# A change to a kernel

A Trainium2 kernel in raw Bass. Each change is traced through the code before it is run; then its result is given, and at the end why.

## The inputs

The reference program's inputs, by name, type and shape:

~~~text
x: float32 [3327, 256]
adj: float32 [3327, 3327]
L0_gnn_W1: float32 [64, 256]
L0_gnn_W2: float32 [64, 64]
L0_gnn_W3: float32 [64, 256]
L0_gnn_U1: float32 [2, 256, 256]
L0_gnn_U2: float32 [2, 256, 256]
L0_gnn_ln_g: float32 [256]
L0_gnn_ln_b: float32 [256]
L0_ffn_gamma: float32 [256]
L0_ffn_beta: float32 [256]
L0_ffn_Wr: float32 [256, 8]
L0_ffn_br: float32 [8]
L0_ffn_W1: float32 [8, 256, 512]
L0_ffn_b1: float32 [8, 512]
L0_ffn_W2: float32 [8, 512, 256]
L0_ffn_b2: float32 [8, 256]
~~~

## The kernel

This version passes the check below. Parts that the changes do not touch are left out, as marked.

~~~python
import concourse.bass as bass
from concourse import mybir
from contextlib import ExitStack
F32 = mybir.dt.float32
I32 = mybir.dt.int32
ALU = mybir.AluOpType
AX = mybir.AxisListType
ACT = mybir.ActivationFunctionType
P = 128
N = 3327
T = -(-N // P)
NP = T * P
LAST = N - (T - 1) * P
D = 256
DK = D // P
DA = 64
TOP_P = 0.9
EPS = 1e-5
CH = 512
CHUNKS = [(c, min(CH, NP - c)) for c in range(0, NP, CH)]
G8 = 8
NC8 = T * G8
WIN0 = 32
WIN = 64
HALVINGS = 3
AIM = 0.4 * WIN
LN16 = 2.772588722239781
MAGIC = 12582912.0
HALF = T // 2
GROUPS = [(g, min(4, T - g)) for g in range(0, T, 4)]
E8 = 8
HID = 512
HC = HID // P
def run_turns(eng, turn):
    for k in range(-2, 2):
        turn(k, k % 2)
    with eng.Fori(0, T // 2 - 2) as m:
        turn(m * 2 + 2, 0)
        turn(m * 2 + 3, 1)
    for k in range(T - 2, T + 2):
        turn(k, k % 2)
def there(i):
    return not isinstance(i, int) or 0 <= i < T
def reach(eng, semaphore, value):
    if not isinstance(value, int) or value > 0:
        eng.wait_ge(semaphore, value)
def build(nc, a, out):
    ctx = ExitStack()
    with ctx:
        gnn = ctx.enter_context(ExitStack())
        def sb(name, shape, dt=F32):
            return gnn.enter_context(nc.sbuf_tensor(name, shape, dt))
        def sb2(name, shape, dt=F32):
            return ctx.enter_context(nc.sbuf_tensor(name, shape, dt))
        def pb(name, cols=512):
            return ctx.enter_context(nc.psum_tensor(name, [P, cols], F32))
        def sem(name):
            return ctx.enter_context(nc.semaphore(name))
        h_dram = nc.dram_tensor("h_dram", (P, T, D), F32, kind="Internal").ap()
        X0 = sb("X0", [P, T, D + 1])
        Xf1 = sb("Xf1", [P, T, D + 1])
        Xa1 = sb("Xa1", [P, T, D])
        QK = sb("QK", [P, NP])
# ... lines 64 to 84 left out
        wq_ps, wq_ok, xn_ok, xt_ps, xt_ok, qk_ps, qk_ok, c1 = (sem(n) for n in (
            "wq_ps", "wq_ok", "xn_ok", "xt_ps", "xt_ok", "qk_ps", "qk_ok", "c1"))
        xall = Xf1[:, :, 0:D]
        with nc.Block() as block:
            @block.sync
            def _(sp):
                sp.dma_start(xall, a["x"].rearrange("(t p) d -> p t d", p=P)).then_inc(x_in, 16)
                sp.dma_start(W1[:, :], a["W1"]).then_inc(w_in, 16)
                sp.dma_start(W2T[:, :], a["W2T"]).then_inc(w_in, 16)
                sp.dma_start(WqkT[:, :, 0:DA], a["W3T"].rearrange("(k p) n -> p k n", p=P)).then_inc(w_in, 16)
                sp.dma_start(U1T[:, :, :, :], a["U1T"].rearrange("s (k p) n -> p s k n", p=P)).then_inc(w_in, 16)
                sp.dma_start(U2T[:, :, :, :], a["U2T"].rearrange("s (k p) n -> p s k n", p=P)).then_inc(w_in, 16)
                sp.wait_ge(w_in, 80)
            @block.gpsimd
            def _(pool):
                pool.memset(ident[:, :], 0.0).then_inc(id0, 1)
                pool.wait_ge(id0, 1)
                pool.affine_select(out=ident[:, :], in_=ident[:, :], compare_op=ALU.not_equal, fill=1.0,
                                   base=0, pattern=[[-1, P]], channel_multiplier=1).then_inc(id1, 1)
            @block.vector
            def _(dve):
                dve.memset(X0[:, :, D:D + 1], 1.0)
                dve.wait_ge(x_in, 16)
                for t in range(T):
                    last = dve.bn_stats(stat[:, t, :], xall[:, t, :])
                last.then_inc(c1, 1)
                dve.wait_ge(c1, 1)
                for t in range(T):
                    last = dve.bn_aggr(mv[:, t, :], stat[:, t, :])
                last.then_inc(c1, 1)
                dve.wait_ge(c1, 2)
                dve.tensor_scalar(rstd[:, :], mv[:, :, 1], EPS, None, ALU.add).then_inc(st_ok, 1)
                dve.wait_ge(sq_ok, 1)
                dve.reciprocal(rstd[:, :], rstd[:, :]).then_inc(c1, 1)
                dve.wait_ge(wq_ps, 1)
                dve.tensor_copy(WqkT[:, :, DA:P], psM[:, 0:P].rearrange("p (k n) -> p k n", k=DK)).then_inc(wq_ok, 1)
                dve.wait_ge(c1, 3)
                for t in range(T):
                    dve.tensor_scalar(X0[:, t, 0:D], xall[:, t, :], mv[:, t, 0:1], rstd[:, t:t + 1],
                                      ALU.subtract, ALU.mult).then_inc(xn_ok, 1)
                dve.wait_ge(xn_ok, T)
                dve.memset(Xf1[:, :, D:D + 1], 1.0)
            @block.scalar
            def _(act):
                act.wait_ge(st_ok, 1)
                act.activation(rstd[:, :], rstd[:, :], ACT.Sqrt).then_inc(sq_ok, 1)
                for t in range(T):
                    act.wait_ge(xt_ps, t + 1)
                    if t >= 1:
                        act.wait_ge(qk_ps, t)
                    act.copy(xT[:, 0:DK, :], psT[t % 2][:, 0:D].rearrange("p (k n) -> p k n", k=DK)).then_inc(xt_ok, 1)
                    act.wait_ge(qk_ps, t + 1)
                    act.copy(QK[:, t * P:(t + 1) * P], psL[t % 2][:, 0:P]).then_inc(qk_ok, 1)
            @block.tensor
            def _(pe):
                pe.wait_ge(w_in, 80)
                for k in range(DK):
                    last = pe.matmul(psM[:, k * DA:(k + 1) * DA], W1[:, k * P:(k + 1) * P], W2T[:, :],
                                     start=True, stop=True)
                last.then_inc(wq_ps, 1)
                pe.wait_ge(id1, 1)
                pe.wait_ge(wq_ok, 1)
                for t in range(T):
                    pe.wait_ge(xn_ok, t + 1)
                    if t >= 2:
                        pe.wait_ge(xt_ok, t - 1)
                    for k in range(DK):
                        last = pe.transpose(psT[t % 2][:, k * P:(k + 1) * P], X0[:, t, k * P:(k + 1) * P], ident[:, :])
                    last.then_inc(xt_ps, 1)
                    pe.wait_ge(xt_ok, t + 1)
                    if t >= 2:
                        pe.wait_ge(qk_ok, t - 1)
                    for k in range(DK):
                        last = pe.matmul(psL[t % 2][:, 0:P], WqkT[:, k, :], xT[:, k, :], start=(k == 0), stop=(k == DK - 1))
                    last.then_inc(qk_ps, 1)
        L = sb("L", [P, NP])
        E = sb("E", [P, 2, NP])
        M = sb("M", [P, NP])
        adj = sb("adj", [P, 2, HALF, P])
        AT = sb("AT", [P, 2, 4, P])
        CL = sb("CL", [P, 2, NC8])
        CE = sb("CE", [P, 2, NC8])
        U = sb("U", [P, WIN])
        cum = sb("cum", [P, WIN])
        wv = sb("wv", [P, WIN])
        ones = sb("ones", [P, WIN])
        nm = sb("nm", [P, 2])
        S = sb("S", [P, 2])
        st = sb("st", [P, 4])
        new = sb("new", [P, 4])
        und = sb("und", [P, 4], I32)
        hiF = sb("hiF", [P, 2])
        tF = sb("tF", [P, 2])
# ... lines 178 to 187 left out
        hx = sb("hx", [P, 2, D])
        def step(s):
            Xf, Xa = (X0, X0) if s == 0 else (Xf1, Xa1)
            qk = QK if s == 0 else QKn
            adj_in = [sem(f"adj_in{h}_{s}") for h in range(2)]
            hx_in = [sem(f"hx_in{h}_{s}") for h in range(2)]
            (adj_used, qw_ok, lg_ps, lg_ev, cl_ok, e_ok, a_ok, t_ps,
             t_ev, at_used, xw_ok, xt_ps, xt_ok, z_ps, h_ok, h_out, ce_ok, ch) = (
                sem(f"{name}_{s}") for name in (
                    "adj_used", "qw_ok", "lg_ps", "lg_ev", "cl_ok", "e_ok", "a_ok", "t_ps",
                    "t_ev", "at_used", "xw_ok", "xt_ps", "xt_ok", "z_ps", "h_ok", "h_out", "ce_ok", "ch"))
            NCH = len(CHUNKS)
            NG = len(GROUPS)
            with nc.Block() as block:
                @block.sync
                def _(sp):
                    for h in range(2):
                        sp.dma_start(adj[:, h, :, :], a["adjT"][0, :, h * HALF:(h + 1) * HALF, :]).then_inc(adj_in[h], 16)
                    with sp.Fori(1, T) as i:
                        for h in range(2):
                            free = sp.snap(i * 2 - 1 + h)
                            src = a["adjT"][bass.ds(i, 1), :, h * HALF:(h + 1) * HALF, :]
                            sp.wait_ge(adj_used, free)
                            sp.dma_start(adj[:, h, :, :], src.rearrange("a p j n -> p (a j) n")).then_inc(adj_in[h], 16)
                @block.gpsimd
                def _(pool):
                    def put(i, p):
                        dst = h_dram[:, bass.ds(i, 1), :]
                        pool.wait_ge(h_ok, i + 1)
                        pool.dma_start(dst, hb[:, p:p + 1, :]).then_inc(h_out, 16)
                    if s == 0:
                        with pool.Fori(0, T // 2) as m:
                            put(m * 2, 0)
                            put(m * 2 + 1, 1)
                    else:
                        for p in range(2):
                            pool.dma_start(hx[:, p:p + 1, :], h_dram[:, p:p + 1, :]).then_inc(hx_in[p], 16)
                        with pool.Fori(0, T // 2 - 1) as m:
                            for p in range(2):
                                put(m * 2 + p, p)
                                pool.dma_start(hx[:, p:p + 1, :], h_dram[:, bass.ds(m * 2 + 2 + p, 1), :]).then_inc(hx_in[p], 16)
                        put(T - 2, 0)
                        put(T - 1, 1)
                    pool.wait_ge(h_out, 16 * T)
                @block.tensor
                def _(pe):
                    def turned(i, p, g):
                        g0, n = GROUPS[g]
# ... lines 236 to 240 left out
                    def attend(i, p, between):
                        pe.wait_ge(a_ok, i + 1)
                        turned(i, p, 0)
                        for g, (g0, n) in enumerate(GROUPS):
                            if g + 1 < NG:
                                turned(i, p, g + 1)
                            if g == 1:
                                between()
                            pe.wait_ge(t_ev, i * NG + g + 1)
                            if g == 0:
                                reach(pe, xw_ok, i)
                            for y in range(n):
                                jt = g0 + y
                                last = pe.matmul(psA[:, 0:D], AT[:, (p * NG + g) % 2, y, :], Xa[:, jt, 0:D],
                                                 start=(jt == 0), stop=(jt == T - 1))
                            last.then_inc(at_used, 1)
                    def post_turn(i, p):
                        pe.wait_ge(xw_ok, i + 1)
                        reach(pe, h_ok, i)
                        for y in range(4):
                            last = pe.transpose(psM[:, y * P:(y + 1) * P], xw[:, p, y // 2, (y % 2) * P:(y % 2 + 1) * P],
                                                ident[:, :])
                        last.then_inc(xt_ps, 1)
                    def post_products(i):
                        pe.wait_ge(xt_ok, i + 1)
                        for y in range(4):
                            w = U1T if y < 2 else U2T
                            last = pe.matmul(psM[:, 0:D], xT[:, y, :], w[:, s, y % 2, :], start=(y == 0), stop=(y == 3))
                        if s == 0:
                            for k in range(DK):
                                last = pe.matmul(psM[:, D:D + P], WqkT[:, k, :], xT[:, 2 + k, :], start=(k == 0), stop=(k == 1))
                        last.then_inc(z_ps, 1)
                    def diffuse(i, p):
                        reach(pe, xw_ok, i - 1)
# ... lines 275 to 299 left out
                @block.scalar
                def _(act):
                    def candidates(i, p):
                        act.wait_ge(cl_ok, i + 1)
                        act.activation(CE[:, p, :], CL[:, p, :], ACT.Exp, bias=nm[:, p:p + 1]).then_inc(ce_ok, 1)
                    def exponentials(i, p):
                        reach(act, t_ps, (i - 1) * NG)
                        act.activation(E[:, p, 0:N], L[:, 0:N], ACT.Exp, bias=nm[:, p:p + 1],
                                       accum_out=S[:, p:p + 1]).then_inc(e_ok, 1)
                    def take_logits(i, p):
                        act.copy(qw[:, p, :], qk[DA:P, bass.ds(i * P, P)]).then_inc(qw_ok, 1)
                        if there(i - 1):
                            act.wait_ge(e_ok, i)
                        for c, (c0, w) in enumerate(CHUNKS):
                            act.wait_ge(lg_ps, i * NCH + c + 1)
                            act.copy(L[:, c0:c0 + w], psL[(p * NCH + c) % 2][:, 0:w]).then_inc(lg_ev, 1)
                    def take_turned(i, p, g):
                        g0, n = GROUPS[g]
                        gb = (p * NG + g) % 2
                        act.wait_ge(t_ps, i * NG + g + 1)
                        reach(act, at_used, i * NG + g - 1)
                        act.copy(AT[:, gb, 0:n, :], psT[gb][:, 0:n * P].rearrange("p (y n) -> p y n", y=n)).then_inc(t_ev, 1)
                    def take_rows(i):
                        act.wait_ge(xt_ps, i + 1)
                        reach(act, z_ps, i)
                        act.copy(xT[:, :, :], psM[:, :].rearrange("p (y n) -> p y n", y=4)).then_inc(xt_ok, 1)
                    def turn(k, p):
                        if there(k - 2):
                            take_rows(k - 2)
                        if there(k - 1):
                            for g in range(NG):
                                take_turned(k - 1, 1 - p, g)
                        if there(k + 1):
                            candidates(k + 1, 1 - p)
                            exponentials(k + 1, 1 - p)
                        if there(k + 2):
                            take_logits(k + 2, p)
                    run_turns(act, turn)
                @block.vector
                def _(dve):
                    n = [0]
                    def link(ins):
                        n[0] += 1
                        ins.then_inc(ch, 1)
                        dve.wait_ge(ch, n[0])
                    def fresh():
                        dve.sem_clear(ch)
                        n[0] = 0
                    c = lambda k: sm[:, k:k + 1]
                    def largest(i, p):
                        fresh()
                        dve.wait_ge(lg_ev, (i + 1) * NCH)
                        link(dve.memset(c(15), 0.0))
                        for t in range(T):
                            w = P if t < T - 1 else LAST
                            last = dve.max(CL[:, p, t * G8:(t + 1) * G8], L[:, t * P:t * P + w])
                        link(last)
                        link(dve.tensor_reduce(c(15), CL[:, p, :], AX.X, ALU.max))
                        dve.tensor_scalar(nm[:, p:p + 1], c(15), -1.0, LN16, ALU.mult, ALU.add).then_inc(cl_ok, 1)
                    def window(C, W, TT, Fh):
                        link(dve.tensor_reduce(c(1), C[:, G8 - 1:NC8:G8], AX.X, ALU.max))
                        for r in range(W // G8):
                            link(dve.max(U[:, r * G8:(r + 1) * G8], C))
                            if r < W // G8 - 1:
                                link(dve.match_replace(C, U[:, r * G8:(r + 1) * G8], C, 0.0))
                        link(dve.tensor_tensor_scan(cum[:, 0:W], ones[:, 0:W], U[:, 0:W], Fh, ALU.mult, ALU.add))
                        link(dve.scalar_tensor_tensor(wv[:, 0:W], cum[:, 0:W], TT, U[:, 0:W], ALU.is_ge, ALU.mult))
                        dve.tensor_reduce(c(2), wv[:, 0:W], AX.X, ALU.max)
                        link(dve.tensor_tensor(c(3), U[:, W - 1:W], c(1), ALU.max))
                        dve.tensor_tensor(new[:, 3:4], c(2), c(3), ALU.is_le)
                        link(dve.tensor_tensor(new[:, 0:1], c(2), c(3), ALU.max))
                        link(dve.scalar_tensor_tensor(wv[:, 0:W], U[:, 0:W], new[:, 0:1], U[:, 0:W], ALU.is_gt, ALU.mult,
                                                      accum_out=c(4)))
                        link(dve.scalar_tensor_tensor(wv[:, 0:W], U[:, 0:W], new[:, 0:1], U[:, 0:W], ALU.is_ge, ALU.mult,
                                                      accum_out=c(5)))
                        link(dve.tensor_scalar(new[:, 1:3], sm[:, 4:6], Fh, None, ALU.add))
                    def any_row(x):
                        link(dve.tensor_scalar(fl[:, 0:1], x, 0.0, None, ALU.is_gt))
                        link(dve.transpose(flT[:, :], fl[:, :]))
                        link(dve.tensor_reduce(fr[:, :], flT[:, :], AX.X, ALU.max))
                        for q in range(4):
                            last = dve.tensor_copy(fg[0:1, q:q + 1], fr[32 * q:32 * q + 1, :])
                        link(last)
                        link(dve.tensor_reduce(open_i[:, :], fg[:, :], AX.X, ALU.max))
                    def still():
                        return dve.value_load(open_i[0:1, 0:1])
                    def bracket(TT):
                        dve.tensor_tensor(gei[:, 0:1], tF[:, 1:2], TT, ALU.is_lt)
                        dve.tensor_tensor(gei[:, 1:2], tF[:, 1:2], TT, ALU.is_lt)
                        dve.tensor_tensor(geo[:, 0:1], tF[:, 1:2], TT, ALU.is_ge)
                        link(dve.tensor_tensor(geo[:, 1:2], tF[:, 1:2], TT, ALU.is_ge))
                        dve.copy_predicated(hiF[:, :], gei[:, :], tF[:, :])
                        link(dve.copy_predicated(loF[:, :], geo[:, :], tF[:, :]))
                    def select(i, p):
                        TT = c(0)
                        fresh()
                        dve.wait_ge(e_ok, i + 1)
                        dve.tensor_scalar(loF[:, 0:1], S[:, p:p + 1], (1 - TOP_P) * 0.9 / NP, None, ALU.mult)
                        dve.tensor_scalar(loF[:, 1:2], S[:, p:p + 1], 0.95, None, ALU.mult)
                        link(dve.tensor_scalar(TT, S[:, p:p + 1], TOP_P, None, ALU.mult))
                        window(CE[:, p, :], WIN0, TT, zer[:, 0:1])
                        dve.tensor_copy(hiF[:, 0:1], new[:, 0:1])
                        dve.tensor_copy(hiF[:, 1:2], new[:, 2:3])
                        link(dve.tensor_copy(st[:, :], new[:, :]))
                        any_row(st[:, 3:4])
                        with dve.While(still):
                            fresh()
                            for _ in range(HALVINGS):
                                link(dve.tensor_scalar(c(6), hiF[:, 0:1].bitcast(I32), 0.5, None, ALU.mult))
                                link(dve.scalar_tensor_tensor(tF[:, 0:1].bitcast(I32), loF[:, 0:1].bitcast(I32), 0.5,
                                                              c(6), ALU.mult, ALU.add))
                                link(dve.scalar_tensor_tensor(M[:, :], E[:, p, :], tF[:, 0:1], E[:, p, :],
                                                              ALU.is_ge, ALU.mult, accum_out=tF[:, 1:2]))
                                bracket(TT)
                            link(dve.scalar_tensor_tensor(c(6), hiF[:, 0:1], -AIM, TT, ALU.mult, ALU.add))
                            dve.tensor_tensor(c(7), loF[:, 1:2], hiF[:, 1:2], ALU.subtract)
                            link(dve.tensor_tensor(c(6), c(6), hiF[:, 1:2], ALU.subtract))
                            link(dve.tensor_scalar(c(7), c(7), 1e-9, None, ALU.max))
                            link(dve.reciprocal(c(7), c(7)))
                            link(dve.tensor_tensor(c(6), c(6), c(7), ALU.mult))
                            link(dve.tensor_scalar(c(6), c(6), 0.0, 0.98, ALU.max, ALU.min))
                            link(dve.tensor_copy(c(8), hiF[:, 0:1].bitcast(I32)))
                            link(dve.scalar_tensor_tensor(c(7), loF[:, 0:1].bitcast(I32), 1.0, c(8), ALU.mult, ALU.subtract))
                            dve.tensor_tensor(c(9), c(6), c(7), ALU.mult)
                            link(dve.tensor_scalar(c(7), c(7), -512.0, None, ALU.is_ge))
                            link(dve.scalar_tensor_tensor(geo[:, 0:1], c(6), 0.0, c(7), ALU.is_le, ALU.max))
                            link(dve.tensor_tensor(tF[:, 0:1].bitcast(I32), c(8), c(9), ALU.add))
                            link(dve.copy_predicated(tF[:, 0:1], geo[:, 0:1], hiF[:, 0:1]))
                            link(dve.scalar_tensor_tensor(M[:, :], E[:, p, :], tF[:, 0:1], E[:, p, :],
                                                          ALU.is_lt, ALU.mult, accum_out=c(6)))
                            for t in range(T):
                                last = dve.max(CE[:, p, t * G8:(t + 1) * G8], M[:, t * P:(t + 1) * P])
                            link(dve.tensor_tensor(tF[:, 1:2], S[:, p:p + 1], c(6), ALU.subtract))
                            window(CE[:, p, :], WIN, TT, tF[:, 1:2])
                            dve.tensor_tensor(c(6), tF[:, 1:2], TT, ALU.is_ge)
                            link(dve.tensor_tensor(c(7), tF[:, 0:1], st[:, 0:1], ALU.is_ge))
                            link(dve.tensor_tensor(c(7), c(6), c(7), ALU.mult))
                            link(dve.tensor_tensor(c(7), c(7), st[:, 3:4], ALU.mult))
                            dve.tensor_copy(tS[:, 0:1], tF[:, 1:2])
                            dve.memset(tS[:, 1:2], 0.0)
                            link(dve.tensor_scalar(c(8), c(6), -1.0, 1.0, ALU.mult, ALU.add))
                            dve.tensor_scalar(geo[:, :], ones[:, 0:2], c(7), None, ALU.mult)
                            link(dve.tensor_scalar(und[:, :], ones[:, 0:4], c(8), st[:, 3:4], ALU.mult, ALU.mult))
                            link(dve.copy_predicated(st[:, 2:4], geo[:, :], tS[:, :]))
                            link(dve.copy_predicated(st[:, :], und[:, :], new[:, :]))
                            bracket(TT)
                            link(dve.copy_predicated(hiF[:, 0:1], und[:, 0:1], new[:, 0:1]))
                            link(dve.copy_predicated(hiF[:, 1:2], und[:, 0:1], new[:, 2:3]))
                            any_row(st[:, 3:4])
                        fresh()
                    def keep(i, p):
                        TT, v, Fg, Fe = c(0), st[:, 0:1], st[:, 1:2], st[:, 2:3]
                        dve.tensor_tensor(c(2), Fe, Fg, ALU.subtract)
                        dve.tensor_tensor(c(3), TT, Fg, ALU.subtract)
                        link(dve.reciprocal(c(1), v))
                        link(dve.tensor_scalar(sm[:, 2:4], sm[:, 2:4], c(1), None, ALU.mult))
                        dve.tensor_scalar(c(10), c(2), MAGIC, -MAGIC, ALU.add, ALU.add)
                        link(dve.tensor_scalar(c(4), c(3), MAGIC, -MAGIC, ALU.add, ALU.add))
                        dve.tensor_scalar(c(10), c(10), 1.0, None, ALU.max)
                        link(dve.tensor_tensor(c(5), c(3), c(4), ALU.is_gt))
                        link(dve.tensor_tensor(c(4), c(4), c(5), ALU.add))
                        link(dve.scalar_tensor_tensor(c(4), c(4), 1.0, c(10), ALU.max, ALU.min))
                        dve.tensor_tensor(c(5), c(10), c(4), ALU.subtract)
                        link(dve.scalar_tensor_tensor(c(8), c(4), v, Fg, ALU.mult, ALU.add))
                        link(dve.scalar_tensor_tensor(c(8), S[:, p:p + 1], 1e-12, c(8), ALU.mult, ALU.max))
                        link(dve.reciprocal(sinv[:, p:p + 1], c(8)))
                        any_row(c(5))
                        with dve.If(still()):
                            fresh()
                            dve.tensor_tensor(c(5), c(5), v, ALU.mult)
                            link(dve.reciprocal(c(6), c(10)))
                            link(dve.tensor_tensor(c(5), c(5), c(6), ALU.mult))
                            link(dve.tensor_scalar(M[:, :], E[:, p, :], v, c(5), ALU.is_equal, ALU.mult))
                            link(dve.scalar_tensor_tensor(E[:, p, :], E[:, p, :], v, E[:, p, :], ALU.is_ge, ALU.mult))
                            dve.tensor_tensor(E[:, p, :], E[:, p, :], M[:, :], ALU.subtract).then_inc(a_ok, 1)
                        with dve.Else():
                            dve.scalar_tensor_tensor(E[:, p, :], E[:, p, :], v, E[:, p, :],
                                                     ALU.is_ge, ALU.mult).then_inc(a_ok, 1)
                        fresh()
                    def rows(i, p):
# ... lines 480 to 484 left out
                        link(dve.tensor_scalar(xw[:, p, 0, :], xw[:, p, 0, :], rinv[:, :], None, ALU.mult))
                        dve.wait_ge(at_used, i * NG + NG)
                        dve.tensor_scalar(xw[:, p, 1, :], psA[:, 0:D], sinv[:, p:p + 1], None, ALU.mult).then_inc(xw_ok, 1)
                        if s == 0:
                            dve.wait_ge(xw_ok, i + 1)
                            dve.tensor_copy(Xf1[:, bass.ds(i, 1), 0:D], xw[:, p, 0:1, :])
                            dve.tensor_copy(Xa1[:, bass.ds(i, 1), :], xw[:, p, 1:2, :])
                    def sums(i, p):
                        if s == 0:
                            prev = X0[:, bass.ds(i, 1), 0:D].rearrange("p a d -> p (a d)")
                        else:
                            dve.wait_ge(hx_in[p], (i - p) * 8 + 16)
                            prev = hx[:, p, :]
                        reach(dve, h_out, i * 16)
                        dve.wait_ge(z_ps, i + 1)
                        if s == 0:
                            dve.tensor_copy(QKn[:, bass.ds(i * P, P)], psM[:, D:D + P])
                        dve.tensor_tensor(hb[:, p, :], psM[:, 0:D], prev, ALU.add).then_inc(h_ok, 1)
                    def turn(k, p):
                        if there(k + 1):
# ... lines 505 to 514 left out
                    dve.memset(fl[:, :], 0.0)
                    link(dve.memset(E[:, :, N:NP], 0.0))
                    run_turns(dve, turn)
        zer = sb("zer", [P, 1])
        geo = sb("geo", [P, 2], I32)
        tS = sb("tS", [P, 2])
        step(0)
        step(1)
        gnn.close()
        xr = sb2("xr", [P, T, D])
        xn = sb2("xn", [P, T, D])
        xnT = sb2("xnT", [P, DK, NP])
        W1e = sb2("W1e", [P, DK, E8, HID])
# ... lines 528 to 545 left out
        with nc.Block() as block:
            @block.sync
            def _(sp):
                sp.dma_start(xn[:, :, :], h_dram).then_inc(f_h, 16)
                sp.dma_start(xr[:, :, :], a["x"].rearrange("(t p) d -> p t d", p=P)).then_inc(f_x, 16)
                sp.dma_start(vec[:, :, :], a["vec"]).then_inc(f_v, 16)
                sp.dma_start(wr[:, :, :], a["Wr"].rearrange("(k p) e -> p k e", p=P)).then_inc(f_v, 16)
                sp.dma_start(brs[:, :], a["br"]).then_inc(f_v, 16)
                sp.dma_start(b2s[:, :], a["b2"]).then_inc(f_v, 16)
                sp.dma_start(b1T[:, :, :], a["b1T"]).then_inc(f_v, 16)
                sp.dma_start(W1e[:, :, :, :], a["W1e"]).then_inc(f_w, 16)
                sp.dma_start(W2e[:, :, :, :], a["W2e"]).then_inc(f_w, 16)
                sp.wait_ge(f_w, 32)
            @block.gpsimd
            def _(pool):
                pool.memset(idn[:, :], 0.0).then_inc(i0, 1)
                pool.wait_ge(i0, 1)
                pool.affine_select(out=idn[:, :], in_=idn[:, :], compare_op=ALU.not_equal, fill=1.0,
                                   base=0, pattern=[[-1, P]], channel_multiplier=1).then_inc(i1, 1)
            @block.vector
            def _(dve):
                n = [0]
                q = [0]
                def link(ins):
                    n[0] += 1
                    ins.then_inc(f_c, 1)
                    dve.wait_ge(f_c, n[0])
                def over_tiles(k):
                    return vec[:, k:k + 1, :].to_broadcast([P, T, D])
# ... lines 575 to 581 left out
                def rsqrt(r, var):
                    q[0] += 1
                    dve.tensor_scalar(r[:, :], var, EPS, None, ALU.add).then_inc(f_sq, 1)
                    dve.wait_ge(f_sqd, q[0])
                    link(dve.reciprocal(r[:, :], r[:, :]))
# ... lines 587 to 607 left out
                link(dve.tensor_tensor(xn[:, :, :], xn[:, :, :], over_tiles(2), ALU.mult))
                dve.tensor_tensor(xn[:, :, :], xn[:, :, :], over_tiles(3), ALU.add).then_inc(f_xn, 1)
                dve.wait_ge(f_rp, 1)
                link(dve.tensor_tensor(rl[:, :, :], banks[4][:, 0:T * E8].rearrange("p (t e) -> p t e", e=E8),
# ... lines 612 to 615 left out
                link(dve.tensor_tensor(wf[:, :, :], rl[:, :, :], top[:, :, 0:1].to_broadcast([P, T, E8]), ALU.subtract))
                dve.tensor_tensor(rl[:, :, :], rl[:, :, :], top[:, :, 1:2].to_broadcast([P, T, E8]), ALU.is_ge).then_inc(f_rl, 1)
                dve.wait_ge(f_rl, 1)
                dve.wait_ge(f_ex, 1)
# ... lines 620 to 624 left out
                for t in range(T):
                    dve.wait_ge(f_bp, t + 1)
                    dve.tensor_tensor(xr[:, t, :], banks[6 + t % 2][:, 0:D], xr[:, t, :], ALU.add).then_inc(f_be, 1)
                dve.wait_ge(f_be, T)
            @block.scalar
            def _(act):
                for k, r in enumerate((r1, r1, r2)):
                    act.wait_ge(f_sq, k + 1)
                    act.activation(r[:, :], r[:, :], ACT.Sqrt).then_inc(f_sqd, 1)
                for g in range(T // 2):
                    act.wait_ge(f_tp, g + 1)
                    act.copy(xnT[:, :, g * 2 * P:(g + 1) * 2 * P],
                             banks[g % 4][:, :].rearrange("p (k n) -> p k n", k=DK)).then_inc(f_te, 1)
                act.wait_ge(f_rl, 1)
                act.activation(wf[:, :, :], wf[:, :, :], ACT.Exp).then_inc(f_ex, 1)
                for t in range(T):
                    act.wait_ge(f_wtp, t + 1)
                    act.copy(wT[:, t, :], banks[5][0:E8, (t % 4) * P:(t % 4 + 1) * P]).then_inc(f_wte, 1)
            @block.tensor
            def _(pe):
                pe.wait_ge(i1, 1)
                pe.wait_ge(f_xn, 1)
                for g in range(T // 2):
                    if g >= 4:
                        pe.wait_ge(f_te, g - 3)
                    for k in range(DK):
                        for u in range(2):
                            last = pe.transpose(banks[g % 4][:, (k * 2 + u) * P:(k * 2 + u + 1) * P],
                                                xn[:, 2 * g + u, k * P:(k + 1) * P], idn[:, :])
                    last.then_inc(f_tp, 1)
                for t in range(T):
                    pe.wait_ge(f_te, t // 2 + 1)
                    for k in range(DK):
                        last = pe.matmul(banks[4][:, t * E8:(t + 1) * E8], xnT[:, k, t * P:(t + 1) * P], wr[:, k, :],
                                         start=(k == 0), stop=(k == DK - 1))
                last.then_inc(f_rp, 1)
                pe.wait_ge(f_wf, 1)
                for t in range(T):
                    if t >= 4:
                        pe.wait_ge(f_wte, t - 3)
                    pe.transpose(banks[5][0:E8, (t % 4) * P:(t % 4 + 1) * P], wf[:, t, :], idn[:, :]).then_inc(f_wtp, 1)
                    pe.wait_ge(f_wte, t + 1)
                    if t >= 2:
                        pe.wait_ge(f_be, t - 1)
                    pe.matmul(banks[6 + t % 2][:, 0:D], wT[:, t, :], b2s[:, :], start=True, stop=True).then_inc(f_bp, 1)
        G = sb2("G", [P, 2, HC, 2 * P])
# ... lines 671 to 673 left out
        (h_psd, g_ok, y_psd, y_ok, ob_ok, o_done0, xc) = (sem(f"g_{k}") for k in range(7))
        NB = T // 2
        with nc.Block() as block:
            @block.tensor
            def _(pe):
                def up(m, e):
                    k8 = m * E8 + e
                    if not (isinstance(m, int) and e < 2):
                        pe.wait_ge(g_ok, k8 - 1)
                    for c in range(HC):
                        for k in range(DK):
                            last = pe.matmul(banks[2 * (e % 2) + c // 2][:, (c % 2) * 2 * P:(c % 2 + 1) * 2 * P],
                                             W1e[:, k, e, c * P:(c + 1) * P], xnT[:, k, bass.ds(m * 2 * P, 2 * P)],
                                             start=(k == 0), stop=(k == DK - 1))
                    last.then_inc(h_psd, 1)
                def down(m, e):
                    k8 = m * E8 + e
                    pe.wait_ge(g_ok, k8 + 1)
                    if not (isinstance(m, int) and e < 2):
                        pe.wait_ge(y_ok, k8 - 1)
                    for u in range(2):
                        for c in range(HC):
                            last = pe.matmul(banks[4 + e % 2][:, u * D:(u + 1) * D], G[:, e % 2, c, u * P:(u + 1) * P],
                                             W2e[:, c, e, :], start=(c == 0), stop=(c == HC - 1))
                    last.then_inc(y_psd, 1)
                def pair(m):
                    up(m, 0)
                    for e in range(E8):
                        if e + 1 < E8:
                            up(m, e + 1)
                        down(m, e)
                pair(0)
                with pe.Fori(1, NB) as m:
                    pair(m)
            @block.scalar
            def _(act):
                def pair(m):
                    for e in range(E8):
                        k8 = m * E8 + e
                        act.wait_ge(h_psd, k8 + 1)
                        if not (isinstance(m, int) and e < 2):
                            act.wait_ge(y_psd, k8 - 1)
                        for c in range(HC):
                            last = act.activation(G[:, e % 2, c, :], banks[2 * (e % 2) + c // 2][:, (c % 2) * 2 * P:(c % 2 + 1) * 2 * P],
                                                  ACT.Gelu, bias=b1T[:, e, c:c + 1])
                        last.then_inc(g_ok, 1)
                pair(0)
                with act.Fori(1, NB) as m:
                    pair(m)
            @block.vector
            def _(dve):
                ws = wfs
                def pair(m):
                    dve.tensor_copy(ws[:, :, :], wf[:, bass.ds(m * 2, 2), :])
                    dve.tensor_copy(acc[:, :, :], xr[:, bass.ds(m * 2, 2), :]).then_inc(xc, 1)
                    dve.wait_ge(xc, m + 1)
                    for e in range(E8):
                        k8 = m * E8 + e
                        dve.wait_ge(y_psd, k8 + 1)
                        for u in range(2):
                            dst = acc[:, u, :]
                            last = dve.scalar_tensor_tensor(dst, banks[4 + e % 2][:, u * D:(u + 1) * D], ws[:, u, e:e + 1],
                                                            acc[:, u, :], ALU.mult, ALU.add)
                            if e < E8 - 1 and u == 1:
                                last.then_inc(y_ok, 1)
                        if e < E8 - 1:
                            dve.wait_ge(y_ok, k8 + 1)
                    last.then_inc(y_ok, 1)
                    dve.wait_ge(y_ok, m * E8 + E8)
                    if not (isinstance(m, int)):
                        dve.wait_ge(o_done0, m * 16)
                    dve.tensor_copy(ob[:, 0, :, :], acc[:, :, :]).then_inc(ob_ok, 1)
                    dve.wait_ge(ob_ok, m + 1)
                pair(0)
                with dve.Fori(1, NB) as m:
                    pair(m)
            @block.sync
            def _(sp):
                with sp.Fori(0, NB - 1) as m:
                    r0 = sp.snap(m * 2 * P)
                    sp.wait_ge(ob_ok, m + 1)
                    sp.dma_start(out[bass.ds(r0, 2 * P), :].rearrange("(u p) d -> p u d", u=2), ob[:, 0, :, :]).then_inc(o_done0, 16)
                sp.wait_ge(ob_ok, NB)
                sp.dma_start(out[(NB - 1) * 2 * P:(NB - 1) * 2 * P + P, :], ob[:, 0, 0, :]).then_inc(o_done0, 16)
                sp.dma_start(out[(NB - 1) * 2 * P + P:N, :], ob[0:LAST, 0, 1, :]).then_inc(o_done0, 16)
                sp.wait_ge(o_done0, 16 * (NB + 1))
_OUT = ((N, D), "float32")
def kernel(**inputs):
# ... lines 762 to 787 left out
    for k, v in lay.items():
        v = np.ascontiguousarray(v)
        arrays[f"in_{k}"] = v
        aps[k] = nc.dram_tensor(f"in_{k}", v.shape, _mybir.dt.from_np(v.dtype), kind="ExternalInput").ap()
    o = nc.dram_tensor("out_0", _OUT[0], _mybir.dt.from_np(np.dtype(_OUT[1])), kind="ExternalOutput").ap()
# ... lines 793 to 796 left out
~~~

## The check

Each version is built for the chip and then run in the instruction-level simulator with its race detector on. The run must end, and the outputs must be finite and agree with the reference within bounds. A version can fail by a data race, a semaphore race, a deadlock, NaN or inf, wrong values, a read of memory that it has not written, or a refusal by the build. The simulator fills memory that was never written with NaN and refuses most reads of bytes that still belong to an earlier tile.

## Change 1, to the kernel above

~~~diff
--- before.py
+++ after.py
@@ -23,7 +23,8 @@
 WIN0 = 32
 WIN = 64
 HALVINGS = 3
-AIM = 0.4 * WIN
+AIM = 0.3 * WIN
+TOP = 16.5
 LN16 = 2.772588722239781
 MAGIC = 12582912.0
 HALF = T // 2
@@ -192,10 +193,10 @@
             adj_in = [sem(f"adj_in{h}_{s}") for h in range(2)]
             hx_in = [sem(f"hx_in{h}_{s}") for h in range(2)]
             (adj_used, qw_ok, lg_ps, lg_ev, cl_ok, e_ok, a_ok, t_ps,
-             t_ev, at_used, xw_ok, xt_ps, xt_ok, z_ps, h_ok, h_out, ce_ok, ch) = (
+             t_ev, at_used, xw_ok, xt_ps, xt_ok, z_ps, h_ok, h_out, ce_ok, ch, g_ok, pch, probe_ok, probed, s_ok) = (
                 sem(f"{name}_{s}") for name in (
                     "adj_used", "qw_ok", "lg_ps", "lg_ev", "cl_ok", "e_ok", "a_ok", "t_ps",
-                    "t_ev", "at_used", "xw_ok", "xt_ps", "xt_ok", "z_ps", "h_ok", "h_out", "ce_ok", "ch"))
+                    "t_ev", "at_used", "xw_ok", "xt_ps", "xt_ok", "z_ps", "h_ok", "h_out", "ce_ok", "ch", "g_ok", "pch", "probe_ok", "probed", "s_ok"))
             NCH = len(CHUNKS)
             NG = len(GROUPS)
             with nc.Block() as block:
@@ -211,6 +212,57 @@
                             sp.dma_start(adj[:, h, :, :], src.rearrange("a p j n -> p (a j) n")).then_inc(adj_in[h], 16)
                 @block.gpsimd
                 def _(pool):
+                    n = [0]
+                    def link(ins):
+                        n[0] += 1
+                        ins.then_inc(pch, 1)
+                        pool.wait_ge(pch, n[0])
+                    q = lambda k: pm[:, k:k + 1]
+                    def guess(i, p):
+                        TG, LT, GE = q(0), q(1), q(2)
+                        pool.sem_clear(pch)
+                        n[0] = 0
+                        pool.wait_ge(s_ok, 1)
+                        pool.sem_clear(s_ok)
+                        pool.tensor_scalar(TG, SG[:, 0:1], TOP_P, None, ALU.mult)
+                        pool.tensor_scalar(loG[:, 1:2], SG[:, 0:1], 0.95, None, ALU.mult)
+                        pool.memset(tb[:, 0:1], TOP)
+                        pool.memset(hiG[:, 1:2], 0.0)
+                        link(pool.tensor_scalar(q(3), SG[:, 0:1], (1 - TOP_P) * 0.9 / NP, None, ALU.mult))
+                        pool.tensor_copy(hiG[:, 0:1], tb[:, 0:1].bitcast(I32))
+                        link(pool.tensor_copy(loG[:, 0:1], q(3).bitcast(I32)))
+                        for r in range(HALVINGS):
+                            link(pool.tensor_tensor(q(3), hiG[:, 0:1], loG[:, 0:1], ALU.add))
+                            pool.tensor_scalar(tG[:, 0:1], q(3), 0.5, None, ALU.mult)
+                            link(pool.tensor_scalar(tb[:, 0:1].bitcast(I32), q(3), 0.5, None, ALU.mult))
+                            pool.tensor_scalar(ntb[:, 0:1], tb[:, 0:1], -1.0, None, ALU.mult).then_inc(probe_ok, 1)
+                            pool.wait_ge(probed, 1)
+                            pool.sem_clear(probed)
+                            link(pool.tensor_scalar(q(4), pr[:, 1:2], float(N), 0.5, ALU.add, ALU.mult))
+                            link(pool.tensor_tensor(q(4), q(4), tb[:, 0:1], ALU.mult))
+                            link(pool.tensor_tensor(tG[:, 1:2], q(4), pr[:, 0:1], ALU.add))
+                            pool.tensor_scalar(LT, tG[:, 1:2], TG, None, ALU.is_lt)
+                            pool.tensor_scalar(GE, tG[:, 1:2], TG, None, ALU.is_ge)
+                            pool.tensor_tensor(dG[:, 0:2], tG[:, :], loG[:, :], ALU.subtract)
+                            link(pool.tensor_tensor(dG[:, 2:4], tG[:, :], hiG[:, :], ALU.subtract))
+                            pool.tensor_scalar(dG[:, 0:2], dG[:, 0:2], GE, None, ALU.mult)
+                            link(pool.tensor_scalar(dG[:, 2:4], dG[:, 2:4], LT, None, ALU.mult))
+                            pool.tensor_tensor(loG[:, :], loG[:, :], dG[:, 0:2], ALU.add)
+                            link(pool.tensor_tensor(hiG[:, :], hiG[:, :], dG[:, 2:4], ALU.add))
+                        link(pool.tensor_copy(tb[:, 0:1].bitcast(I32), hiG[:, 0:1]))
+                        pool.tensor_tensor(q(5), loG[:, 1:2], hiG[:, 1:2], ALU.subtract)
+                        pool.tensor_tensor(q(6), loG[:, 0:1], hiG[:, 0:1], ALU.subtract)
+                        pool.tensor_tensor(q(4), TG, hiG[:, 1:2], ALU.subtract)
+                        link(pool.tensor_scalar(q(3), tb[:, 0:1], AIM, None, ALU.mult))
+                        pool.memset(q(7), -1.0)
+                        pool.tensor_scalar(q(5), q(5), 1e-9, None, ALU.max)
+                        link(pool.tensor_tensor(q(4), q(4), q(3), ALU.subtract))
+                        link(pool.tensor_tensor(q(5), q(5), q(7), ALU.pow))
+                        link(pool.tensor_tensor(q(4), q(4), q(5), ALU.mult))
+                        link(pool.tensor_scalar(q(4), q(4), 0.0, 0.98, ALU.max, ALU.min))
+                        link(pool.tensor_tensor(q(4), q(4), q(6), ALU.mult))
+                        link(pool.tensor_tensor(q(4), q(4), hiG[:, 0:1], ALU.add))
+                        pool.tensor_copy(aimed[:, p:p + 1].bitcast(I32), q(4)).then_inc(g_ok, 1)
                     def put(i, p):
                         dst = h_dram[:, bass.ds(i, 1), :]
                         pool.wait_ge(h_ok, i + 1)
@@ -222,10 +274,19 @@
                     else:
                         for p in range(2):
                             pool.dma_start(hx[:, p:p + 1, :], h_dram[:, p:p + 1, :]).then_inc(hx_in[p], 16)
-                        with pool.Fori(0, T // 2 - 1) as m:
+                        guess(0, 0)
+                        guess(1, 1)
+                        guess(2, 0)
+                        with pool.Fori(0, T // 2 - 2) as m:
                             for p in range(2):
                                 put(m * 2 + p, p)
                                 pool.dma_start(hx[:, p:p + 1, :], h_dram[:, bass.ds(m * 2 + 2 + p, 1), :]).then_inc(hx_in[p], 16)
+                                guess(m * 2 + 3 + p, 1 - p)
+                        put(T - 4, 0)
+                        pool.dma_start(hx[:, 0:1, :], h_dram[:, T - 2:T - 1, :]).then_inc(hx_in[0], 16)
+                        guess(T - 1, 1)
+                        put(T - 3, 1)
+                        pool.dma_start(hx[:, 1:2, :], h_dram[:, T - 1:T, :]).then_inc(hx_in[1], 16)
                         put(T - 2, 0)
                         put(T - 1, 1)
                     pool.wait_ge(h_out, 16 * T)
@@ -306,6 +367,14 @@
                         reach(act, t_ps, (i - 1) * NG)
                         act.activation(E[:, p, 0:N], L[:, 0:N], ACT.Exp, bias=nm[:, p:p + 1],
                                        accum_out=S[:, p:p + 1]).then_inc(e_ok, 1)
+                    def probe(i, p):
+                        act.wait_ge(e_ok, i + 1)
+                        act.copy(SG[:, 0:1], S[:, p:p + 1]).then_inc(s_ok, 1)
+                        for r in range(HALVINGS):
+                            act.wait_ge(probe_ok, i * HALVINGS + r + 1)
+                            act.activation(QK[:, 0:N], E[:, p, 0:N], ACT.Relu, bias=ntb[:, 0:1], accum_out=pr[:, 0:1])
+                            act.activation(QK[:, 0:N], E[:, p, 0:N], ACT.Sign, bias=ntb[:, 0:1],
+                                           accum_out=pr[:, 1:2]).then_inc(probed, 1)
                     def take_logits(i, p):
                         act.copy(qw[:, p, :], qk[DA:P, bass.ds(i * P, P)]).then_inc(qw_ok, 1)
                         if there(i - 1):
@@ -330,8 +399,11 @@
                             for g in range(NG):
                                 take_turned(k - 1, 1 - p, g)
                         if there(k + 1):
-                            candidates(k + 1, 1 - p)
+                            if s == 0:
+                                candidates(k + 1, 1 - p)
                             exponentials(k + 1, 1 - p)
+                            if s == 1:
+                                probe(k + 1, 1 - p)
                         if there(k + 2):
                             take_logits(k + 2, p)
                     run_turns(act, turn)
@@ -350,11 +422,14 @@
                         fresh()
                         dve.wait_ge(lg_ev, (i + 1) * NCH)
                         link(dve.memset(c(15), 0.0))
-                        for t in range(T):
-                            w = P if t < T - 1 else LAST
-                            last = dve.max(CL[:, p, t * G8:(t + 1) * G8], L[:, t * P:t * P + w])
-                        link(last)
-                        link(dve.tensor_reduce(c(15), CL[:, p, :], AX.X, ALU.max))
+                        if s == 0:
+                            for t in range(T):
+                                w = P if t < T - 1 else LAST
+                                last = dve.max(CL[:, p, t * G8:(t + 1) * G8], L[:, t * P:t * P + w])
+                            link(last)
+                            link(dve.tensor_reduce(c(15), CL[:, p, :], AX.X, ALU.max))
+                        else:
+                            link(dve.tensor_reduce(c(15), L[:, 0:N], AX.X, ALU.max))
                         dve.tensor_scalar(nm[:, p:p + 1], c(15), -1.0, LN16, ALU.mult, ALU.add).then_inc(cl_ok, 1)
                     def window(C, W, TT, Fh):
                         link(dve.tensor_reduce(c(1), C[:, G8 - 1:NC8:G8], AX.X, ALU.max))
@@ -390,6 +465,27 @@
                         link(dve.tensor_tensor(geo[:, 1:2], tF[:, 1:2], TT, ALU.is_ge))
                         dve.copy_predicated(hiF[:, :], gei[:, :], tF[:, :])
                         link(dve.copy_predicated(loF[:, :], geo[:, :], tF[:, :]))
+                    def below(p, TT):
+                        link(dve.scalar_tensor_tensor(M[:, :], E[:, p, :], tF[:, 0:1], E[:, p, :],
+                                                      ALU.is_lt, ALU.mult, accum_out=c(6)))
+                        for t in range(T):
+                            last = dve.max(CE[:, p, t * G8:(t + 1) * G8], M[:, t * P:(t + 1) * P])
+                        link(dve.tensor_tensor(tF[:, 1:2], S[:, p:p + 1], c(6), ALU.subtract))
+                        window(CE[:, p, :], WIN, TT, tF[:, 1:2])
+                        dve.tensor_tensor(c(6), tF[:, 1:2], TT, ALU.is_ge)
+                        link(dve.tensor_tensor(c(7), tF[:, 0:1], st[:, 0:1], ALU.is_ge))
+                        link(dve.tensor_tensor(c(7), c(6), c(7), ALU.mult))
+                        link(dve.tensor_tensor(c(7), c(7), st[:, 3:4], ALU.mult))
+                        dve.tensor_copy(tS[:, 0:1], tF[:, 1:2])
+                        dve.memset(tS[:, 1:2], 0.0)
+                        link(dve.tensor_scalar(c(8), c(6), -1.0, 1.0, ALU.mult, ALU.add))
+                        dve.tensor_scalar(geo[:, :], ones[:, 0:2], c(7), None, ALU.mult)
+                        link(dve.tensor_scalar(und[:, :], ones[:, 0:4], c(8), st[:, 3:4], ALU.mult, ALU.mult))
+                        link(dve.copy_predicated(st[:, 2:4], geo[:, :], tS[:, :]))
+                        link(dve.copy_predicated(st[:, :], und[:, :], new[:, :]))
+                        bracket(TT)
+                        link(dve.copy_predicated(hiF[:, 0:1], und[:, 0:1], new[:, 0:1]))
+                        link(dve.copy_predicated(hiF[:, 1:2], und[:, 0:1], new[:, 2:3]))
                     def select(i, p):
                         TT = c(0)
                         fresh()
@@ -397,10 +493,20 @@
                         dve.tensor_scalar(loF[:, 0:1], S[:, p:p + 1], (1 - TOP_P) * 0.9 / NP, None, ALU.mult)
                         dve.tensor_scalar(loF[:, 1:2], S[:, p:p + 1], 0.95, None, ALU.mult)
                         link(dve.tensor_scalar(TT, S[:, p:p + 1], TOP_P, None, ALU.mult))
-                        window(CE[:, p, :], WIN0, TT, zer[:, 0:1])
-                        dve.tensor_copy(hiF[:, 0:1], new[:, 0:1])
-                        dve.tensor_copy(hiF[:, 1:2], new[:, 2:3])
-                        link(dve.tensor_copy(st[:, :], new[:, :]))
+                        if s == 0:
+                            window(CE[:, p, :], WIN0, TT, zer[:, 0:1])
+                            dve.tensor_copy(hiF[:, 0:1], new[:, 0:1])
+                            dve.tensor_copy(hiF[:, 1:2], new[:, 2:3])
+                            link(dve.tensor_copy(st[:, :], new[:, :]))
+                        else:
+                            dve.wait_ge(g_ok, i + 1)
+                            dve.tensor_copy(tF[:, 0:1], aimed[:, p:p + 1])
+                            dve.memset(hiF[:, 0:1], TOP)
+                            dve.memset(hiF[:, 1:2], 0.0)
+                            dve.memset(st[:, 0:1], TOP)
+                            dve.memset(st[:, 1:3], 0.0)
+                            link(dve.memset(st[:, 3:4], 1.0))
+                            below(p, TT)
                         any_row(st[:, 3:4])
                         with dve.While(still):
                             fresh()
@@ -425,26 +531,7 @@
                             link(dve.scalar_tensor_tensor(geo[:, 0:1], c(6), 0.0, c(7), ALU.is_le, ALU.max))
                             link(dve.tensor_tensor(tF[:, 0:1].bitcast(I32), c(8), c(9), ALU.add))
                             link(dve.copy_predicated(tF[:, 0:1], geo[:, 0:1], hiF[:, 0:1]))
-                            link(dve.scalar_tensor_tensor(M[:, :], E[:, p, :], tF[:, 0:1], E[:, p, :],
-                                                          ALU.is_lt, ALU.mult, accum_out=c(6)))
-                            for t in range(T):
-                                last = dve.max(CE[:, p, t * G8:(t + 1) * G8], M[:, t * P:(t + 1) * P])
-                            link(dve.tensor_tensor(tF[:, 1:2], S[:, p:p + 1], c(6), ALU.subtract))
-                            window(CE[:, p, :], WIN, TT, tF[:, 1:2])
-                            dve.tensor_tensor(c(6), tF[:, 1:2], TT, ALU.is_ge)
-                            link(dve.tensor_tensor(c(7), tF[:, 0:1], st[:, 0:1], ALU.is_ge))
-                            link(dve.tensor_tensor(c(7), c(6), c(7), ALU.mult))
-                            link(dve.tensor_tensor(c(7), c(7), st[:, 3:4], ALU.mult))
-                            dve.tensor_copy(tS[:, 0:1], tF[:, 1:2])
-                            dve.memset(tS[:, 1:2], 0.0)
-                            link(dve.tensor_scalar(c(8), c(6), -1.0, 1.0, ALU.mult, ALU.add))
-                            dve.tensor_scalar(geo[:, :], ones[:, 0:2], c(7), None, ALU.mult)
-                            link(dve.tensor_scalar(und[:, :], ones[:, 0:4], c(8), st[:, 3:4], ALU.mult, ALU.mult))
-                            link(dve.copy_predicated(st[:, 2:4], geo[:, :], tS[:, :]))
-                            link(dve.copy_predicated(st[:, :], und[:, :], new[:, :]))
-                            bracket(TT)
-                            link(dve.copy_predicated(hiF[:, 0:1], und[:, 0:1], new[:, 0:1]))
-                            link(dve.copy_predicated(hiF[:, 1:2], und[:, 0:1], new[:, 2:3]))
+                            below(p, TT)
                             any_row(st[:, 3:4])
                         fresh()
                     def keep(i, p):
@@ -518,6 +605,16 @@
         zer = sb("zer", [P, 1])
         geo = sb("geo", [P, 2], I32)
         tS = sb("tS", [P, 2])
+        pm = sb("pm", [P, 8])
+        tb = sb("tb", [P, 1])
+        loG = sb("loG", [P, 2])
+        hiG = sb("hiG", [P, 2])
+        tG = sb("tG", [P, 2])
+        dG = sb("dG", [P, 4])
+        SG = sb("SG", [P, 1])
+        ntb = sb("ntb", [P, 1])
+        pr = sb("pr", [P, 2])
+        aimed = sb("aimed", [P, 2])
         step(0)
         step(1)
         gnn.close()
~~~

### Trace

1. The hunks in order.
 - Constants: `AIM = 0.3 * WIN`, new `TOP = 16.5`.
 - Semaphores: per step, five new names, `g_ok, pch, probe_ok, probed, s_ok`.
 - Pool: new `guess`, using `pm, SG, loG, hiG, tb, tG, dG, ntb, pr, aimed`. The step 1 loop has `T // 2 - 2` trips with the last `put`s written out.
 - Scalar: new `probe`, which writes `SG`, `QK`, `pr`. In `turn`, `candidates` runs only when `s == 0` and `probe` only when `s == 1`.
 - Vector `largest`: the `dve.max` loop into `CL` runs only for `s == 0`. Step 1 reduces `L[:, 0:N]` into `c(15)`.
 - Vector `select`: the body after the aimed threshold moves to `below`. Step 1 starts from `aimed` and `TOP` in place of `window`.
 - Ten small SBUF tensors are added after `tS`.

2. Constants and space. N = 3327 gives T = 26, NP = 3328, LAST = 127, HALVINGS = 3, CHUNKS = 7 (six of 512 and one of 256), NG = 7. The new tensors hold 8+1+2+2+2+4+1+1+2+2 = 25 fp32 values per partition, 100 bytes before padding. The total cannot be formed from the printed lines and the growth is small. The five extra semaphores per step give 27 per step with the `adj_in` and `hx_in` pairs, so 54 for two steps. That count is not alarming against the 256 on the core, of which some are reserved, although the whole count is partly left out.

3. Pool trip count in step 1. `guess(0..2)` come first. The loop m = 0..10 does puts 0..21, loads hx rows 2..23 and runs guesses 3..24. At m = 0: put(0,0), load row 2, guess(3,1), put(1,1), load row 3, guess(4,0). At m = 10: puts 20 and 21, guesses 23 and 24. The tail does put(22,0), load row 24, guess(25,1), put(23,1), load row 25, put(24,0), put(25,1). That is 26 puts and 26 guesses, with slots equal to index parity. `h_out` reaches 16*26, which agrees with the final wait.

4. Could `s_ok` or `probed` be met by the wrong increment? Scalar does `act.copy(SG...).then_inc(s_ok, 1)`, then waits `probe_ok >= i*3 + 1`. Pool waits `s_ok` for 1, clears it, and only later increments `probe_ok`. The next `s_ok` increment comes after `probe_ok` reached 3i+3, hence after the clear. `probed` rises by 1 at the Sign activation; Pool waits, clears, and only then issues the next `ntb` write that raises `probe_ok`. For i = 0 the values waited for are 1, 2, 3; for i = 13, 40, 41, 42; for i = 25, 76, 77, 78. No second increment can precede a clear.

5. Could the clear of `pch` meet a pending increment? The last `link` in `guess` waits for its own count, and the instruction after it increments `g_ok` instead. Every `pch` increment is therefore waited for before the next `sem_clear(pch)`. That closes it.

6. Are the shared bytes of the probe ordered? `ntb` is rewritten only after `pool.wait_ge(probed, 1)`, when both activations are done. `pr` is read by linked instructions that finish before the next `probe_ok`. `SG` is read before the first `probe_ok` of its turn. `aimed[:, p]` is read after `dve.wait_ge(g_ok, i + 1)`. Its rewrite in guess(i+2) sits behind probe(i+2), which follows `take_turned(i, ...)` on Scalar and so `a_ok` i+1. `keep` writes E after that same `g_ok` wait, hence after the probes read E. Core-to-core hazards on Pool do not arise, since each operand stays on its own partitions.

7. Does probe dump results over live bytes? It writes `QK[:, 0:N]`, while step 1 sets `qk = QKn`, so the printed logits path reads QKn. `diffuse` is partly left out, and nothing printed reads QK in step 1.

8. Is there a cycle between Scalar and Pool? At Scalar turn k, probe(k+1) needs guess(k+1), which is behind put(k-2) and so `h_ok` k-1. That needs `take_rows(k-2)`, which Scalar does first in the same turn. The order of the Vector turn is left out, so this closes only on the printed side.

9. Which waits leave with `candidates`? Its first line is `act.wait_ge(cl_ok, i + 1)`. In the earlier version `candidates(k + 1, 1 - p)` stood directly before `exponentials(k + 1, 1 - p)`, so the wait also covered the latter. In step 1 `exponentials` keeps only `reach(act, t_ps, (i - 1) * NG)`. Yet it reads `bias=nm[:, p:p + 1]`, which Vector writes at the end of `largest` with `.then_inc(cl_ok, 1)`.
 Does another wait order that write before this read?

10. First trips of Scalar in step 1. Turn k = -2: `there(-4)`, `there(-3)` and `there(-1)` are false, and `take_logits(0, 0)` runs. It waits `lg_ps` 1..7 and raises `lg_ev` to 7. Turn k = -1: `there(-3)` and `there(-2)` are false, `there(0)` is true. `exponentials(0, 0)` calls `reach(act, t_ps, -7)`, and `reach` emits nothing for a value not above 0. The Exp activation reading `nm[:, 0:1]` therefore follows the seventh copy with no wait at all.
 Vector's `largest(0, 0)` begins `dve.wait_ge(lg_ev, 7)`, then clears c(15), reduces 3327 columns of L, and only then writes `nm[:, 0:1]`. Nothing Scalar has waited for can come after that write, since the write depends on Scalar's own seventh copy. The Scalar read and the Vector write of `nm[:, 0:1]` are unordered on every schedule.

11. Middle trip, i = 12, p = 0. `exponentials` waits only `t_ps >= 77`, which covers rows through 10. That wait does not name `largest(12)`. Any indirect order there would hang on the left-out Vector turn, but step 10 does not need it.
 The last trip, i = 25, has the same form with `t_ps >= 168`.

12. A second consequence concerns L. `take_logits(1, 1)` waits `e_ok >= 1`, formerly implying that `largest(0)` had finished reading L through `cl_ok`. Now `e_ok` 1 says only that Scalar's Exp finished. Probe(0) waits on Pool, and Pool's guess(0) waits on `s_ok` and `probed`, both raised by Scalar, and otherwise only on its own `pch`. The reads of `L[:, 0:N]` in `largest(0)` and the writes of L in `take_logits(1)` are likewise unordered. In time the probe's six long activations may hide this, but no semaphore does.

13. Would memory contents hide the fault as an unwritten read? `nm` was written in step 0, so the bytes hold old finite values. The Trainium skill's overview says the engines run in parallel and synchronize only through semaphores, and that unsynced access to the same memory is a hazard. The stale bias would also change E's scale, possibly giving wrong values, but the unordered pair is met earlier.

14. Other operands. The Pool instructions touch SBUF only, so the PSUM ban is not met. Sign and Relu write SBUF with accumulator outputs. Whether Pool takes `ALU.pow` is not stated by the Trainium skill, and a refusal there stays a small possibility. In `below`, `st` holds TOP, 0, 0, 1 before use, and CE is written in full by the 26 `dve.max` instructions before `window` reads it.

15. Weighing. The semaphore handshakes of the guess hold, and the counts agree. The fault certain on every schedule is the lost `cl_ok` wait: Scalar's `exponentials(0, 0)` in step 1 reads `nm[:, 0:1]` while `largest(0, 0)` on Vector writes it. The L overwrite comes second and wrong values behind both. The forecast is a data race on `nm`.

Verdict before the run: it fails with a data race (chance of passing: 3 in 100).

### Result

The version failed with a data race.

~~~text
RaceCondition: Single-core race (core 0)
READ(L) without proper synchronization with prior op WRITE(L) which is Activation instruction #528, but this READ is only synchronized with Activation instructions through #527.
Prior Instruction I-5618 : ACT TensorCopy wait:S[lg_ps_1]>=6 out=[dt.float32@L_set+2560:[[3328, 128], [1, 512]]] in=[dt.float32@bank1_set:[[512, 128], [1, 512]]]  update:S[lg_ev_1]++1
Current Instruction I-5621 : ACT Activation out=[dt.float32@E_set:[[6656, 128], [1, 3327]], dt.float32@S_set:[[2, 128], [1, 1]]] in=[dt.float32@L_set:[[3328, 128], [1, 3327]], dt.float32@nm_set:[[2, 128], [1, 1]], 1, 0] func=ActivationFunctionType.Exp  update:S[e_ok_1]++1
~~~

## Trying a fix

Step 9 found this fault, the `cl_ok` wait lost with `candidates`. The message shows another pair of it: Exp I-5621 reads L, while `lg_ev_1` of the seventh copy, I-5618 (#528), is waited for by nothing on Scalar. `cl_ok` orders L and `nm`.

~~~diff
--- before.py
+++ after.py
@@ -365,4 +365,5 @@
                         act.activation(CE[:, p, :], CL[:, p, :], ACT.Exp, bias=nm[:, p:p + 1]).then_inc(ce_ok, 1)
                     def exponentials(i, p):
+                        act.wait_ge(cl_ok, i + 1)
                         reach(act, t_ps, (i - 1) * NG)
                         act.activation(E[:, p, 0:N], L[:, 0:N], ACT.Exp, bias=nm[:, p:p + 1],
~~~

`largest(i)` raises `cl_ok` after `lg_ev` has counted all seven copies and after `nm` is written, so the wait orders both operands, and L's overwrite behind `e_ok`. Step 0 merely repeats a wait. It adds no cycle: `largest(i)` needs copies from Scalar's previous turn. Still untested are the back-to-back Relu and Sign writes of QK, Pool's arithmetic and a left-out user of `ce_ok`. A pass is more likely than not. Chance of passing: 72 in 100.

The patched version failed with a data race.

~~~text
RaceCondition: Single-core race (core 0)
WRITE(QK) without proper synchronization with prior op WRITE(QK) which is Activation instruction #532, but this WRITE is only synchronized with Activation instructions through #531.
Prior Instruction I-5632 : ACT Activation wait:S[probe_ok_1]>=1 out=[dt.float32@QK_set:[[3328, 128], [1, 3327]], dt.float32@pr_set:[[2, 128], [1, 1]]] in=[dt.float32@E_set:[[6656, 128], [1, 3327]], dt.float32@ntb_set:[[1, 128], [1, 1]], 1, 0] func=ActivationFunctionType.Relu 
Current Instruction I-5633 : ACT Activation out=[dt.float32@QK_set:[[3328, 128], [1, 3327]], dt.float32@pr_set+1:[[2, 128], [1, 1]]] in=[dt.float32@E_set:[[6656, 128], [1, 3327]], dt.float32@ntb_set:[[1, 128], [1, 1]], 1, 0] func=ActivationFunctionType.Sign  update:S[probed_1]++1
~~~

### A second try, on top of the first

The first fault is gone: Exp now passes, and a second fault that it hid shows. Sign I-5633 writes `QK[:, 0:N]`, which Relu I-5632 (#532) also writes, while Scalar is synchronized only through #531. In `probe` the Relu waits for `probe_ok_1` but increments nothing, and the Sign follows it directly; queue order does not count as completion. Both activations of `probe` came with the change. Separate rounds are safe: `probed`, then Pool's next `probe_ok`, stands between a Sign and the following Relu. A repair can let Scalar wait for the Relu. `probed` belongs to Pool, so a new semaphore `relu_ok`, counted over all rounds, is a small cure. No same slip shows in the printed lines of `guess`, whose rewrites follow a later `link`.

~~~diff
--- before.py
+++ after.py
@@ -194,8 +194,8 @@
             hx_in = [sem(f"hx_in{h}_{s}") for h in range(2)]
             (adj_used, qw_ok, lg_ps, lg_ev, cl_ok, e_ok, a_ok, t_ps,
-             t_ev, at_used, xw_ok, xt_ps, xt_ok, z_ps, h_ok, h_out, ce_ok, ch, g_ok, pch, probe_ok, probed, s_ok) = (
+             t_ev, at_used, xw_ok, xt_ps, xt_ok, z_ps, h_ok, h_out, ce_ok, ch, g_ok, pch, probe_ok, probed, s_ok, relu_ok) = (
                 sem(f"{name}_{s}") for name in (
                     "adj_used", "qw_ok", "lg_ps", "lg_ev", "cl_ok", "e_ok", "a_ok", "t_ps",
-                    "t_ev", "at_used", "xw_ok", "xt_ps", "xt_ok", "z_ps", "h_ok", "h_out", "ce_ok", "ch", "g_ok", "pch", "probe_ok", "probed", "s_ok"))
+                    "t_ev", "at_used", "xw_ok", "xt_ps", "xt_ok", "z_ps", "h_ok", "h_out", "ce_ok", "ch", "g_ok", "pch", "probe_ok", "probed", "s_ok", "relu_ok"))
             NCH = len(CHUNKS)
             NG = len(GROUPS)
@@ -374,5 +374,7 @@
                         for r in range(HALVINGS):
                             act.wait_ge(probe_ok, i * HALVINGS + r + 1)
-                            act.activation(QK[:, 0:N], E[:, p, 0:N], ACT.Relu, bias=ntb[:, 0:1], accum_out=pr[:, 0:1])
+                            act.activation(QK[:, 0:N], E[:, p, 0:N], ACT.Relu, bias=ntb[:, 0:1],
+                                           accum_out=pr[:, 0:1]).then_inc(relu_ok, 1)
+                            act.wait_ge(relu_ok, i * HALVINGS + r + 1)
                             act.activation(QK[:, 0:N], E[:, p, 0:N], ACT.Sign, bias=ntb[:, 0:1],
                                            accum_out=pr[:, 1:2]).then_inc(probed, 1)
~~~

`relu_ok` rises once a round, so the awaited values run from 1 to 78, like those of `probe_ok`, and Sign then starts after Relu. The wait depends on Scalar's own Relu alone and adds no cycle. Two more semaphores over the two steps are a small addition. A left-out wait for `ce_ok` in step 1, Pool's arithmetic and the order in the left-out Vector turn remain untested. A pass is likely. Chance of passing: 77 in 100.

The patched version passed the check.

The pass confirms both waits together; `relu_ok` was not run alone, nor was the patched version run on a chip. The patch cures: Exp again follows the write of `nm` and all seven copies, and Sign follows Relu. Step 0's `cl_ok` wait is redundant.
"of the seventh copy, I-5618" is false: `lg_ps_1` >= 6 and offset 2560 make it the sixth, c = 5.
"It adds no cycle" and the `ce_ok` risk guessed at left-out Vector lines. No other printed place needs mending.

## Why change 1 failed

The messages give the rule for Scalar: an access there needs synchronization even with its own engine's earlier write, for a read after a write and for a write after a write. Before the change `cl_ok`, raised after all of `lg_ev`, protected Exp; QK had no such pair.

A chip would be harmed by the first: Exp could take `nm` before Vector writes it. For the second no harm is shown: no printed line reads QK in step 1, and Relu and Sign put their sums in different columns of `pr`. There `relu_ok` may only quiet the check, as far as the printed lines go. The Trainium skill's VectorE page also reports stale same-engine reads, a ScalarE accumulator result among them.

The trace in hindsight. Steps 9 and 10 decided it: the lost `cl_ok` wait leaves the first Exp with none. The first pair reported is different: Scalar's copy and Scalar's read of L, which no step tested.

Step 15 is false on this, with its forecast of "a data race on `nm`": the first message names L.

Step 6 rests on the wait for `probed`, which comes after both activations; it cannot order Sign behind Relu in the same round, and step 6 did not ask about that pair. Step 7 never tested Relu and Sign both writing `QK[:, 0:N]`. Step 8 rested on the left-out Vector turn; the pass shows no deadlock.

The L overwrite of step 12 is absent from the patched version: `e_ok` again follows `cl_ok`. On step 14, the patched version keeps `ALU.pow` on Pool and passed, so it was not refused.

To carry over. When a helper is made conditional, list every access its wait protected in the helpers after it, including that engine's reads of its own earlier writes, and find another wait for each. Test an added helper for writes of the same scratch bytes that follow each other on one engine with no wait between them.
